# A change to a kernel

A Trainium2 kernel in Tile. Each change is traced through the code before it is run; then its result is given, and at the end why.

## The inputs

From the reference program:

~~~python
kernel_name = 'mk_adj_resnorm_d1_adj_64_67bb22'
def setup_inputs(seed: int = 0):
    np.random.seed(seed)
    _w = jnp.asarray
    def _rec_inputs():
        import jax
        import jax.numpy as jnp
        _gk = jax.random.key(seed)
        x = -0.000929 + 1 * jax.random.normal(jax.random.fold_in(_gk, 1), (8, 2048, 64), jnp.float32)
        _w = (1.0 + jnp.arange(2048, dtype=jnp.float32)) ** -0.5
        _w = _w / _w.mean()
        _pij = jnp.clip(0.00390625 * _w[:, None] * _w[None, :], 0.0, 1.0)
        _a = jax.random.uniform(jax.random.fold_in(_gk, 2), (2048, 2048)) < _pij
        adj = _a.astype(jnp.int32)
        return x, adj
    x, adj = _rec_inputs()
    def _L0_gnn_setup():
        import jax, jax.numpy as jnp
        import numpy as np
        NEG = -1e+16
        LN_EPS = 1e-05
        def _gat_layer(h, mask, b):
            scores = jnp.einsum('...nd,...md->...nm', h, h)
            scores = jnp.where(mask, scores, NEG)
            attn = jax.nn.softmax(scores, axis=-1)
            return jnp.einsum('...nm,...md->...nd', attn, h) + b
        key = jax.random.key(seed)
        ks = jax.random.split(key, 6)
        B, N, C, H, D = (8, 2048, 64, 4, 64)
        x = jax.random.normal(ks[0], (B, N, C), dtype=jnp.float32)
        graph = jax.random.randint(ks[1], (N, N), 0, 2, dtype=jnp.int32)
        bnd_h = float(np.sqrt(6.0 / (C + D)))
        Wh = jax.random.uniform(ks[2], (H, D, C), jnp.float32, -bnd_h, bnd_h)
        bh = jnp.zeros((H, D), jnp.float32)
        bnd_o = float(np.sqrt(6.0 / (H * D + D)))
        Wo = jax.random.uniform(ks[3], (D, H * D), jnp.float32, -bnd_o, bnd_o)
        bo = jnp.zeros((D,), jnp.float32)
        gamma = jnp.ones((D,), jnp.float32)
        beta = jnp.zeros((D,), jnp.float32)
        return {'x': x, 'graph': graph, 'Wh': Wh, 'bh': bh, 'Wo': Wo, 'bo': bo, 'gamma': gamma, 'beta': beta}
    _L0_gnn_all = _L0_gnn_setup()
    _L0_gnn_in = {k: v for k, v in _L0_gnn_all.items() if k in ('Wh', 'bh', 'Wo', 'bo', 'gamma', 'beta', )}
    del _L0_gnn_all
    return {
        "x": x,
        "adj": adj,
        "L0_gnn_Wh": _L0_gnn_in["Wh"],
        "L0_gnn_bh": _L0_gnn_in["bh"],
        "L0_gnn_Wo": _L0_gnn_in["Wo"],
        "L0_gnn_bo": _L0_gnn_in["bo"],
        "L0_gnn_gamma": _L0_gnn_in["gamma"],
        "L0_gnn_beta": _L0_gnn_in["beta"],
    }
~~~

## The kernel

This version passes the check below. Parts that the changes do not touch are left out, as marked.

~~~python
from contextlib import ExitStack
import math
import concourse.bass as bass
import concourse.tile as tile
from concourse import mybir
from concourse.masks import make_identity
from concourse._compat import with_exitstack
F32 = mybir.dt.float32
I32 = mybir.dt.int32
BF16 = mybir.dt.bfloat16
AF = mybir.ActivationFunctionType
OP = mybir.AluOpType
AX = mybir.AxisListType
NEG = -1e16
EPS = 1e-5
SLOPE = 0.2
FMAX = 3.4028234663852886e38
BIG = 1e16
# ... lines 19 to 21 left out
LOG_LOW = -63.0
@with_exitstack
def general_kernel(ctx: ExitStack, tc: tile.TileContext, x, adj, Wh, bh, Wo, bo, gamma, beta, out):
    nc = tc.nc
    B, N, C = x.shape
    H, D, _ = Wh.shape
    P = 128
    NB = N // P
    GI = 2
    GR = GI * P
    NG = NB // GI
    HP = H // 2
    HALF = N // 2
    const = ctx.enter_context(tc.tile_pool(name="const", bufs=1))
    big = ctx.enter_context(tc.tile_pool(name="big", bufs=1))
    epool = ctx.enter_context(tc.tile_pool(name="epool", bufs=4 * GI))
    work = ctx.enter_context(tc.tile_pool(name="work", bufs=1))
    small = ctx.enter_context(tc.tile_pool(name="small", bufs=8))
    psum = ctx.enter_context(tc.tile_pool(name="psum", bufs=2, space=bass.MemoryType.PSUM))
    def slot(dtype, name):
        return epool.tile([P, N], dtype, tag="e", name=name)
    def bank(name):
        return psum.tile([P, 512], F32, tag="t", name=name)
    turn = [0]
    def evacuate(dst, src):
        turn[0] += 1
        if turn[0] % 2:
            nc.scalar.copy(dst, src)
        else:
            nc.vector.tensor_copy(dst, src)
    ident = const.tile([P, P], F32, name="ident")
    make_identity(nc, ident)
    whT = const.tile([P, H * D], F32, name="whT")
    woT = const.tile([P, HP, D], F32, name="woT")
    bh2 = const.tile([P, HP], F32, name="bh2")
    bo2 = const.tile([P, 1], F32, name="bo2")
    gam = const.tile([P, D], F32, name="gam")
    bet = const.tile([P, D], F32, name="bet")
    mhalf = const.tile([P, 2 * GI], F32, name="mhalf")
    nc.gpsimd.memset(mhalf, -0.5)
    xT = {}
    def load_x(bp):
        st = slot(F32, f"x{bp}").rearrange("p (c b d) -> p c b d", b=2, d=C)
        for b2 in range(2):
            nc.sync.dma_start(out=st[:, :, b2, :], in_=x[2 * bp + b2].rearrange("(c p) d -> p c d", p=P))
        return st
    def transpose_x(bp, st):
        xT[bp] = big.tile([P, N], F32, tag="xT", name=f"xT{bp}", bufs=2)
        for c in range(N // 512):
            p = bank(f"px{bp}_{c}")
            for k in range(4):
                nc.tensor.transpose(p[:, k * P:(k + 1) * P],
                                    st[:, 4 * c + k].rearrange("p b d -> p (b d)"), ident)
            evacuate(xT[bp][:, c * 512:(c + 1) * 512], p)
    x0 = load_x(0)
    ws = slot(F32, "ws")
    wst = ws[:, :2 * HP * C].rearrange("p (q r c) -> p q r c", q=HP, r=2)
# ... lines 79 to 82 left out
    with nc.allow_non_contiguous_dma(reason="a few hundred bytes of parameters"):
# ... lines 84 to 86 left out
    nc.gpsimd.dma_start(out=gam, in_=gamma.partition_broadcast(P))
    nc.gpsimd.dma_start(out=bet, in_=beta.partition_broadcast(P))
    pw = bank("pw")
    for q in range(HP):
        nc.tensor.transpose(pw[:, q * P:(q + 1) * P], wst[:, q].rearrange("p r c -> p (r c)"), ident)
        nc.tensor.transpose(pw[:, 256 + q * D:256 + (q + 1) * D], wos[:, q * P:(q + 1) * P], ident[:D, :D])
    nc.vector.tensor_copy(whT, pw[:, :H * D])
    nc.vector.tensor_copy(woT.rearrange("p q d -> p (q d)"), pw[:, 256:256 + HP * D])
    hNs = [big.tile([P, NB, 3, D], F32, name=f"hN{k}") for k in range(2)]
    h2N = big.tile([P, NB, 3, D], F32, name="h2N")
    h2T = big.tile([P, N], F32, name="h2T")
    for t in hNs + [h2N]:
        nc.gpsimd.memset(t[:, :, 1, :], 1.0)
    bias = {}
    def load_mask(r):
        st = slot(I32, f"adj{r}")
        nc.sync.dma_start(out=st, in_=adj[r * P:(r + 1) * P, :])
        diag = st[:, r * P:(r + 1) * P]
        nc.vector.tensor_tensor(diag, diag, ident, OP.add)
        bias[r] = const.tile([P, N], BF16, name=f"bias{r}")
        nc.gpsimd.tensor_scalar(bias[r], st, 0.0, NEG, OP.is_le, OP.mult)
    class Unit:
        def __init__(self, n, bp, b2, hp):
            self.n, self.bp, self.b2, self.hp = n, bp, b2, hp
            self.second = hp is None
            self.E = {}
        def prepare(self):
            if self.second:
                self.hT, self.hN = h2T, h2N
                return
            if self.bp not in xT:
                transpose_x(self.bp, x0)
            n, rows = self.n, slice(self.b2 * C, (self.b2 + 1) * C)
            w = whT[rows, self.hp * P:(self.hp + 1) * P]
            xt = xT[self.bp]
            self.hT = big.tile([P, N], F32, tag="hT", name=f"hT{n}")
            for c in range(N // 512):
                p = bank(f"ph{n}_{c}")
                nc.tensor.matmul(p, w, xt[rows, c * 512:(c + 1) * 512], start=True, stop=True)
                evacuate(self.hT[:, c * 512:(c + 1) * 512], p)
            self.hN = hNs[n % 2]
            for c in range(NB // 4):
                p = bank(f"pn{n}_{c}")
                for k in range(4):
                    m = 4 * c + k
                    nc.tensor.matmul(p[:, k * P:(k + 1) * P], xt[rows, m * P:(m + 1) * P], w,
                                     start=True, stop=True)
                pv = p.rearrange("p (m j d) -> p m j d", m=4, j=2)
                for j in range(2):
                    evacuate(self.hN[:, 4 * c:4 * c + 4, 2 * j, :], pv[:, :, j, :])
        def scores(self, g, step):
            n = self.n
            i, half = divmod(step, 2)
            r = g * GI + i
            if half == 0:
                if r not in bias:
                    load_mask(r)
                for j in range(2):
                    self.E[g, i, j] = (slot(F32, f"e{n}_{g}_{i}_{j}"),
                                       small.tile([P, 2], F32, tag="mx", name=f"mx{n}_{g}_{i}_{j}"))
            ps = [psum.tile([P, HALF], F32, tag="s", name=f"s{n}_{g}_{step}_{j}") for j in range(2)]
            for c in range(HALF // 512):
                for j in range(2):
                    rows = slice(j * D, (j + 1) * D)
                    c0 = half * HALF + c * 512
                    nc.tensor.matmul(ps[j][:, c * 512:(c + 1) * 512], self.hT[rows, r * P:(r + 1) * P],
                                     self.hT[rows, c0:c0 + 512], start=True, stop=True)
            cols = slice(half * HALF, (half + 1) * HALF)
            for j in range(2):
                e, mx = self.E[g, i, j]
                nc.vector.tensor_tensor_reduce(
                    out=e[:, cols], in0=ps[j], in1=bias[r][:, cols], scale=-1.0,
                    scalar=mx[:, 0:1] if half else FMAX, op0=OP.add, op1=OP.min,
                    accum_out=mx[:, half:half + 1])
                if half:
                    nc.scalar.activation(e, e, AF.Exp, bias=mx[:, 1:2], scale=-1.0)
        def values(self, g, between):
            n = self.n
            O = [psum.tile([P, GR], F32, tag=f"o{j}", name=f"o{n}_{g}_{j}", bufs=1) for j in range(2)]
            def turned(m):
                p = bank(f"pt{n}_{g}_{m}")
                for j in range(2):
                    for i in range(GI):
                        k = (j * GI + i) * P
                        nc.tensor.transpose(p[:, k:k + P], self.E[g, i, j][0][:, m * P:(m + 1) * P], ident)
                t = work.tile([P, 512], F32, tag="et", name=f"et{n}_{g}_{m}", bufs=2)
                if m % 8 in (1, 4, 7):
                    nc.vector.tensor_copy(t, p)
                else:
                    nc.scalar.copy(t, p)
                return t
            t = None
            for m in range(NB):
# ... lines 180 to 183 left out
                ahead = turned(m + 1) if m + 1 < NB else None
                for j in range(2):
                    nc.tensor.matmul(O[j], self.hN[:, m, j:j + 2, :].rearrange("p a d -> p (a d)"),
                                     t[:, j * GR:(j + 1) * GR], start=(m == 0), stop=(m == NB - 1))
# ... lines 188 to 192 left out
            rz = work.tile([P, GR], F32, tag="rz", name=f"rz{n}_{g}")
            z = work.tile([P, GR], F32, tag="z", name=f"z{n}_{g}")
            nc.vector.reciprocal(rz[lo], O[0][hi])
            nc.vector.reciprocal(rz[hi], O[1][lo])
            nc.vector.tensor_mul(z[lo], O[0][lo], rz[lo])
            nc.vector.tensor_mul(z[hi], O[1][hi], rz[hi])
            b = bo2 if self.second else bh2[:, self.hp:self.hp + 1]
            nc.vector.tensor_scalar(z, z, b, None, OP.add)
            nc.vector.scalar_tensor_tensor(z, z, SLOPE, z, OP.mult, OP.max)
            return lambda: self.finish(g, z) if self.second else self.project(g, z)
        def project(self, g, z):
            p = bank(f"pp{self.n}_{g}")
            w = woT[:, self.hp, :]
            rows = slice(self.b2 * D, (self.b2 + 1) * D)
            nc.tensor.matmul(p[rows, :GR], w, z, start=True, stop=True)
            for i in range(GI):
                nc.tensor.matmul(p[:, GR + i * D:GR + (i + 1) * D], z[:, i * P:(i + 1) * P], w,
                                 start=True, stop=True)
            hT = h2T[rows, g * GR:(g + 1) * GR]
            hN = h2N[:, g * GI:(g + 1) * GI, 2 * self.b2, :]
            pn = p[:, GR:GR + GI * D].rearrange("p (i d) -> p i d", i=GI)
            if self.hp == 0:
                nc.vector.tensor_copy(hT, p[rows, :GR])
                nc.vector.tensor_copy(hN, pn)
            else:
                nc.vector.tensor_add(hT, hT, p[rows, :GR])
                nc.vector.tensor_add(hN, hN, pn)
        def finish(self, g, z):
            n, K = self.n, 2 * GI
            p = bank(f"pf{n}_{g}")
            for i in range(GI):
                nc.tensor.transpose(p[:, i * P:(i + 1) * P], z[:, i * P:(i + 1) * P], ident)
                r = (g * GI + i) * P
                nc.tensor.transpose(p[:, GR + i * P:GR + (i + 1) * P], xT[self.bp][:, r:r + P], ident)
            rows = p.rearrange("p (s k d) -> p s k d", s=2, d=D)
            y = work.tile([P, K, D], F32, tag="y", name=f"y{n}_{g}", bufs=2)
            def norm(src, tag):
                st = small.tile([P, 4, K], F32, tag="st", name=f"st{n}_{g}_{tag}", bufs=2)
                sq = work.tile([P, K, D], F32, tag="rz", name=f"sq{n}_{g}_{tag}")
                nc.vector.tensor_reduce(st[:, 0, :], src, AX.X, OP.add)
                nc.vector.tensor_scalar(st[:, 0, :], st[:, 0, :], 1.0 / D, None, OP.mult)
                nc.vector.tensor_tensor(y, src, st[:, 0, :].unsqueeze(2).to_broadcast([P, K, D]), OP.subtract)
                nc.vector.tensor_mul(sq, y, y)
                nc.vector.tensor_reduce(st[:, 1, :], sq, AX.X, OP.add)
                nc.vector.tensor_scalar(st[:, 2, :], st[:, 1, :], 1.0 / D, EPS, OP.mult, OP.add)
                nc.gpsimd.tensor_tensor(st[:, 3, :], st[:, 2, :], mhalf, OP.pow)
                nc.vector.tensor_mul(y, y, st[:, 3, :].unsqueeze(2).to_broadcast([P, K, D]))
            norm(rows[:, 0], 0)
            nc.vector.tensor_mul(y, y, gam.unsqueeze(1).to_broadcast([P, K, D]))
            nc.vector.tensor_add(y, y, bet.unsqueeze(1).to_broadcast([P, K, D]))
            nc.vector.tensor_add(y, y, rows[:, 1])
            norm(y, 1)
            yv = y.rearrange("p (i b) d -> p i b d", b=2)
            for b2 in range(2):
                nc.sync.dma_start(
                    out=out[2 * self.bp + b2, g * GR:(g + 1) * GR, :].rearrange("(i p) d -> p i d", p=P),
                    in_=yv[:, :, b2, :])
    units = []
    for bp in range(B // 2):
        for b2 in range(2):
            for hp in range(HP):
                units.append(Unit(len(units), bp, b2, hp))
        units.append(Unit(len(units), bp, 0, None))
    todo = [(u, g) for u in units for g in range(NG)]
    started = False
    rest = None
    xst = None
    for k, (u, g) in enumerate(todo):
        if not started:
            if rest is not None:
                rest()
                rest = None
            if g == 0:
                u.prepare()
            for s in range(2 * GI):
                u.scores(g, s)
        v, gv = todo[k + 1] if k + 1 < len(todo) else (None, 0)
        started = v is not None and not (v.second and gv == 0)
        if started and gv == 0:
            v.prepare()
        if u.second and u.bp + 1 < B // 2:
            if g == NG - 5:
                xst = load_x(u.bp + 1)
            if g == NG - 3:
                transpose_x(u.bp + 1, xst)
        def between(s):
            nonlocal rest
            if started:
                v.scores(gv, s)
            if s == 1 and rest is not None:
                rest()
                rest = None
        rest = u.values(g, between)
    rest()
@with_exitstack
def fast_kernel(ctx: ExitStack, tc: tile.TileContext, x, adj, Wh, bh, Wo, bo, gamma, beta, out, flag):
    nc = tc.nc
    B, N, C = x.shape
    H, D, _ = Wh.shape
    P = 128
    NB = N // P
    W = 512
    NC = N // W
    CB = W // P
# ... lines 297 to 307 stand in the diff
    def slot(shape, dtype, name):
        return epool.tile(shape, dtype, tag="e", name=name)
# ... lines 310 to 329 stand in the diff
    woT = const.tile([P, HP, D], F32, name="woT")
    bhb = const.tile([P, H * D], F32, name="bhb")
# ... lines 332 to 339 stand in the diff
        for h in range(2):
            st = slot([P, NB // 2, 2, C], F32, f"x{bp}_{h}")
            for b2 in range(2):
                nc.sync.dma_start(out=st[:, :, b2, :],
                                  in_=x[2 * bp + b2, h * N // 2:(h + 1) * N // 2].rearrange("(c p) d -> p c d", p=P))
            sts.append(st)
        return sts
    def transpose_x(bp, sts, h):
        if h == 0:
            xT[bp] = big.tile([P, N], F32, tag="xT", name=f"xT{bp}", bufs=1)
        p = spsum(f"px{bp}_{h}")
        for k in range(NB // 2):
            nc.tensor.transpose(p[:, k * P:(k + 1) * P], sts[h][:, k].rearrange("p b d -> p (b d)"), ident)
        nc.scalar.copy(xT[bp][:, h * 1024:(h + 1) * 1024], p)
    x0 = load_x(0)
    ws = slot([P, 1024], F32, "ws")
    wst = ws[:, :2 * HP * C].rearrange("p (q r c) -> p q r c", q=HP, r=2)
    for r in range(2):
        nc.scalar.dma_start(out=wst[:, :, r, :], in_=Wh.rearrange("(q e) d c -> (e d) q c", e=2))
    wos = ws[:D, 512:512 + H * D]
    nc.scalar.dma_start(out=wos, in_=Wo)
    nc.gpsimd.dma_start(out=bhb, in_=bh.rearrange("h d -> (h d)").partition_broadcast(P))
    for r in range(2):
        nc.gpsimd.dma_start(out=bob[:, r, :], in_=bo.partition_broadcast(P))
# ... lines 364 to 393 stand in the diff
    nc.vector.tensor_copy(whT, pw[:, :H * D])
    nc.vector.tensor_copy(woT.rearrange("p q d -> p (q d)"), pw[:, 256:256 + HP * D])
    h2T = {}
    class Unit:
# ... lines 398 to 404 stand in the diff
                if self.second:
                    self.hT = h2T[self.bp]
                    return
                if h == 0:
                    self.hT = big.tile([P, N], F32, tag="hT", name=f"hT{n}")
                rows = slice(self.b2 * C, (self.b2 + 1) * C)
                p = spsum(f"ph{n}_{h}")
                for q in range(2):
                    nc.tensor.matmul(p[:, q * W:(q + 1) * W], whT[rows, self.hp * P:(self.hp + 1) * P],
                                     xT[self.bp][rows, (2 * h + q) * W:(2 * h + q + 1) * W], start=True, stop=True)
                nc.scalar.copy(self.hT[:, h * 1024:(h + 1) * 1024], p)
                return
            if h == 0:
                self.hN = big.tile([P, NB, P], F32, tag="hN", name=f"hN{n}")
            p = spsum(f"pn{n}_{h}")
            for k in range(NB // 2):
                m = h * NB // 2 + k
                nc.tensor.transpose(p[:, k * P:(k + 1) * P], self.hT[:, m * P:(m + 1) * P], ident)
            b = bob.rearrange("p r d -> p (r d)") if self.second else bhb[:, self.hp * P:(self.hp + 1) * P]
            nc.vector.tensor_add(self.hN[:, h * NB // 2:(h + 1) * NB // 2, :], p.rearrange("p (m d) -> p m d", d=P),
                                 b.unsqueeze(1).to_broadcast([P, NB // 2, P]))
        def scores(self, c, m):
            ps = spsum(f"s{self.n}_{c}_{m}")
            for j in range(2):
                rows = slice(j * D, (j + 1) * D)
                nc.tensor.matmul(ps[:, j * W:(j + 1) * W], self.hT[rows, m * P:(m + 1) * P],
                                 self.hT[rows, c * W:(c + 1) * W], start=True, stop=True)
            e = slot([P, 2, W], F32, f"e{self.n}_{c}_{m}")
            nc.vector.tensor_tensor(e, ps.rearrange("p (j i) -> p j i", j=2),
                                    mask[c][:, m, :].unsqueeze(1).to_broadcast([P, 2, W]), OP.subtract)
            nc.scalar.activation(e, e, AF.Exp, bias=shifts[:, 1:2] if self.second else shifts[:, 0:1], scale=1.0)
# ... lines 436 to 498 stand in the diff
                rows = slice(self.b2 * D, (self.b2 + 1) * D)
                nc.tensor.matmul(p[rows, :], woT[:, self.hp, :], z, start=True, stop=True)
                dst = h2T[self.bp][rows, c * W:(c + 1) * W]
                if self.hp == 0:
                    nc.scalar.copy(dst, p[rows, :])
                else:
# ... lines 505 to 544 stand in the diff
        order += firsts[:1]
        if bp and bp < B // 2 - 1:
            order.append((bp - 1, 0, None))
        order += firsts[1:]
    order += [(B // 2 - 2, 0, None), (B // 2 - 1, 0, None)]
    units = [Unit(n, *o) for n, o in enumerate(order)]
    PER = NB // BATCH
    periods = [(u, c, q) for u in units for c in range(NC) for q in range(PER)]
    total = len(periods)
# ... lines 554 to 580 stand in the diff
        now = []
# ... lines 582 to 626 stand in the diff
    nc.sync.dma_start(out=flag, in_=fl)
def gat_kernel(tc: tile.TileContext, x, adj, Wh, bh, Wo, bo, gamma, beta, out):
    nc = tc.nc
    with tc.tile_pool(name="flags", bufs=1, space=bass.MemoryType.DRAM) as pool:
        flag = pool.tile([1, 1], I32, name="flag")
        with tc.manual_schedule():
            fast_kernel(tc, x, adj, Wh, bh, Wo, bo, gamma, beta, out, flag)
        again = nc.values_load(flag, min_val=0, max_val=1)
        with tc.If(again > 0):
            general_kernel(tc, x, adj, Wh, bh, Wo, bo, gamma, beta, out)
_INS = ["x", "adj", "L0_gnn_Wh", "L0_gnn_bh", "L0_gnn_Wo", "L0_gnn_bo", "L0_gnn_gamma", "L0_gnn_beta"]
_OUTS = [((8, 2048, 64), "float32")]
def kernel(**inputs):
    import numpy as _np
    import concourse.bacc as _bacc
    import concourse.tile as _tile
    from concourse import mybir as _mybir
    from concourse.bass_utils import run_bass_kernel_spmd as _run
    nc = _bacc.Bacc("TRN2", target_bir_lowering=False, num_devices=1)
    arrays, args = {}, []
    for name in _INS:
        a = _np.ascontiguousarray(inputs[name])
        arrays[f"in_{name}_dram"] = a
        args.append(nc.dram_tensor(f"in_{name}_dram", a.shape, _mybir.dt.from_np(a.dtype), kind="ExternalInput").ap())
    for i, (shape, dtype) in enumerate(_OUTS):
        dt = _mybir.dt.from_np(_np.dtype(dtype))
        args.append(nc.dram_tensor(f"out_{i}_dram", shape, dt, kind="ExternalOutput").ap())
    with _tile.TileContext(nc) as tc:
        gat_kernel(tc, *args)
    r = _run(nc, [arrays], core_ids=[0])
    got = tuple(r.results[0][f"out_{i}_dram"] for i in range(len(_OUTS)))
    return got[0]
~~~

## The check

Each version is built for the chip and then run in the instruction-level simulator with its race detector on. The run must end, and the outputs must be finite and agree with the reference within bounds. A version can fail by a data race, a semaphore race, a deadlock, NaN or inf, wrong values, a read of memory that it has not written, or a refusal by the build. The simulator fills memory that was never written with NaN and refuses most reads of bytes that still belong to an earlier tile. Tile gives a tile its slot at its first write; tiles of one tag take their slots in the order in which the code first writes them, while other ready work may be reordered; a deadlock over slots is found when the kernel is built.

## Change 1, to the kernel above

~~~diff
--- before.py
+++ after.py
@@ -297,11 +297,12 @@
     HP = H // 2
     BATCH = 4
     K = 2 * CB
+    DIRECT = 3
     const = ctx.enter_context(tc.tile_pool(name="const", bufs=1))
     big = ctx.enter_context(tc.tile_pool(name="big", bufs=2))
-    epool = ctx.enter_context(tc.tile_pool(name="epool", bufs=12))
+    epool = ctx.enter_context(tc.tile_pool(name="epool", bufs=14))
     accs = ctx.enter_context(tc.tile_pool(name="accs", bufs=2))
-    work = ctx.enter_context(tc.tile_pool(name="work", bufs=6))
+    work = ctx.enter_context(tc.tile_pool(name="work", bufs=7))
     small = ctx.enter_context(tc.tile_pool(name="small", bufs=4))
     psum = ctx.enter_context(tc.tile_pool(name="psum", bufs=3, space=bass.MemoryType.PSUM))
     dram = ctx.enter_context(tc.tile_pool(name="scratch", bufs=4, space=bass.MemoryType.DRAM))
@@ -310,20 +311,28 @@
     def spsum(name, dtype=F32):
         n = 2 * W * 4 // mybir.dt.size(dtype)
         return psum.tile([P, n], dtype, tag="s", name=name)
-    def tpsum(name):
-        return psum.tile([P, W], F32, tag="t", name=name, bufs=1)
+    def opsum(name):
+        return psum.tile([P, W], F32, tag="o", name=name, bufs=2)
     def wtile(name):
         return work.tile([P, W], F32, tag="w", name=name)
     ident = const.tile([P, P], F32, name="ident")
     make_identity(nc, ident)
     identb = const.tile([P, P], BF16, name="identb")
     nc.vector.tensor_copy(identb, ident)
-    ones = const.tile([P, D], F32, name="ones")
+    identi = const.tile([P, P], I32, name="identi")
+    nc.vector.tensor_copy(identi, ident)
+    centre = const.tile([P, 2, D], F32, name="centre")
+    nc.vector.tensor_scalar(centre.rearrange("p r d -> p (r d)"), ident, 1.0, None, OP.mult)
+    for r in range(2):
+        half = centre[r * D:(r + 1) * D, r, :]
+        nc.vector.tensor_scalar(half, half, -1.0 / D, None, OP.add)
+    ones = const.tile([P, 32], F32, name="ones")
     nc.gpsimd.memset(ones, 1.0)
-    shifts = const.tile([P, 3], F32, name="shifts")
+    shifts = const.tile([P, 4], F32, name="shifts")
     nc.gpsimd.memset(shifts[:, 0:1], -SHIFT1)
     nc.gpsimd.memset(shifts[:, 1:2], -SHIFT2)
     nc.gpsimd.memset(shifts[:, 2:3], BIG)
+    nc.gpsimd.memset(shifts[:, 3:4], EPS)
     mhalf = const.tile([P, K], F32, name="mhalf")
     nc.gpsimd.memset(mhalf, -0.5)
     whT = const.tile([P, H * D], F32, name="whT")
@@ -332,8 +341,8 @@
     bob = const.tile([P, 2, D], F32, name="bob")
     gam = const.tile([P, D], F32, name="gam")
     bet = const.tile([P, D], F32, name="bet")
-    stat = const.tile([P, 2, 8], F32, name="stat")
-    nc.gpsimd.memset(stat, 0.0)
+    chunks = (B // 2) * (2 * HP + 1) * NC
+    zall = const.tile([P, chunks, 8], F32, name="zall")
     xT = {}
     def load_x(bp):
         sts = []
@@ -364,30 +373,27 @@
     nc.gpsimd.dma_start(out=gam, in_=gamma.partition_broadcast(P))
     nc.gpsimd.dma_start(out=bet, in_=beta.partition_broadcast(P))
     mask = [const.tile([P, NB, W], BF16, name=f"mask{c}") for c in range(NC)]
-    def load_adj(r, h):
-        st = slot([P, N // 2], I32, f"adj{r}_{h}")
-        nc.sync.dma_start(out=st, in_=adj[r * P:(r + 1) * P, h * N // 2:(h + 1) * N // 2])
+    def load_adj(c, g):
+        st = slot([P, CB, 2 * P], I32, f"adj{c}_{g}")
+        nc.sync.dma_start(out=st, in_=adj[c * W:(c + 1) * W, g * 2 * P:(g + 1) * 2 * P].rearrange("(r p) m -> p r m", p=P))
         return st
-    def build_mask(r, h, st):
-        if r // (NB // 2) == h:
-            c0 = r * P - h * N // 2
-            nc.vector.tensor_tensor(st[:, c0:c0 + P], st[:, c0:c0 + P], ident, OP.add)
-        m = slot([P, N // 2], BF16, f"mrow{r}_{h}")
-        if h == 0:
-            nc.scalar.activation(m, st, AF.Relu, bias=shifts[:, 2:3], scale=-BIG)
-        else:
-            nc.vector.tensor_scalar(m, st, 0.0, BIG, OP.is_le, OP.mult)
-        p = spsum(f"pm{r}_{h}", BF16)
-        for k in range(NB // 2):
-            nc.tensor.transpose(p[:, k * P:(k + 1) * P], m[:, k * P:(k + 1) * P], identb)
-        c, i0 = divmod(r * P, W)
-        dst = mask[c][:, h * NB // 2:(h + 1) * NB // 2, i0:i0 + P]
-        src = p[:, :NB // 2 * P].rearrange("p (m i) -> p m i", i=P)
-        if h == 0:
-            nc.vector.tensor_copy(dst, src)
-        else:
-            nc.scalar.copy(dst, src)
-    pw = tpsum("pw")
+    def mask_rows(c, g, st):
+        if g // 2 == c:
+            for k in range(2):
+                r = 2 * (g % 2) + k
+                d = st[:, r, k * P:(k + 1) * P]
+                nc.gpsimd.tensor_tensor(d, d, identi, OP.add)
+        m = work.tile([P, CB, 2 * P], BF16, tag="w", name=f"mrow{c}_{g}")
+        nc.scalar.activation(m, st, AF.Relu, bias=shifts[:, 2:3], scale=-BIG)
+        return m
+    def mask_turn(c, g, m):
+        p = spsum(f"pm{c}_{g}", BF16)
+        for k in range(2):
+            for r in range(CB):
+                i = (k * CB + r) * P
+                nc.tensor.transpose(p[:, i:i + P], m[:, r, k * P:(k + 1) * P], identb)
+        nc.vector.tensor_copy(mask[c][:, 2 * g:2 * g + 2, :], p[:, :2 * W].rearrange("p (k i) -> p k i", k=2))
+    pw = opsum("pw")
     for q in range(HP):
         nc.tensor.transpose(pw[:, q * P:(q + 1) * P], wst[:, q].rearrange("p r c -> p (r c)"), ident)
         nc.tensor.transpose(pw[:, 256 + q * D:256 + (q + 1) * D], wos[:, q * P:(q + 1) * P], ident[:D, :D])
@@ -398,7 +404,7 @@
         def __init__(self, n, bp, b2, hp):
             self.n, self.bp, self.b2, self.hp = n, bp, b2, hp
             self.second = hp is None
-            self.osb, self.rz, self.acc, self.accd, self.O = {}, {}, {}, {}, {}
+            self.terms, self.zt, self.z, self.O = {}, {}, {}, {}
         def prepare(self, part):
             n, h = self.n, part % 2
             if part < 2:
@@ -436,63 +442,61 @@
             return e
         def values(self, c, m, e):
             if m == 0:
-                self.O[c] = psum.tile([P, W], F32, tag="o", name=f"o{self.n}_{c}", bufs=1)
+                self.O[c] = opsum(f"o{self.n}_{c}")
             for j in range(2):
                 nc.tensor.matmul(self.O[c][j * D:(j + 1) * D, :], self.hN[:, m, j * D:(j + 1) * D], e[:, j, :],
                                  start=(m == 0), stop=(m == NB - 1))
-        def add_up(self, c, es):
-            first = c not in self.acc
-            if first:
-                self.acc[c] = accs.tile([P, 2, W], F32, tag="acc", name=f"acc{self.n}_{c}")
-                self.accd[c] = [es[3]]
-                nc.gpsimd.tensor_tensor(self.acc[c], es[0], es[1], OP.add)
-                nc.gpsimd.tensor_tensor(self.acc[c], self.acc[c], es[2], OP.add)
-                return
-            for e in es[:3]:
-                nc.gpsimd.tensor_tensor(self.acc[c], self.acc[c], e, OP.add)
-            if len(self.accd[c]) == 1:
-                held = self.accd[c][0]
-                t = accs.tile([P, 2, W], F32, tag="accd", name=f"accd{self.n}_{c}", bufs=1)
-                nc.vector.tensor_tensor(t, held, es[3], OP.add)
-                self.accd[c] = [t, 2]
+        def add_up(self, c, m, e):
+            if m == 0:
+                self.terms[c] = [e]
+            elif m == 1:
+                acc = accs.tile([P, 2, W], F32, tag="acc", name=f"acc{self.n}_{c}")
+                nc.gpsimd.tensor_tensor(acc, self.terms[c][0], e, OP.add)
+                self.terms[c] = [acc]
+            elif m < NB - DIRECT:
+                acc = self.terms[c][0]
+                nc.gpsimd.tensor_tensor(acc, acc, e, OP.add)
             else:
-                t = self.accd[c][0]
-                nc.vector.tensor_tensor(t, t, es[3], OP.add)
-                self.accd[c][1] += 1
-        def finish0(self, c):
-            self.osb[c] = wtile(f"osb{self.n}_{c}")
-            nc.scalar.copy(self.osb[c], self.O[c])
-            nc.vector.tensor_tensor(self.acc[c], self.acc[c], self.accd[c][0], OP.add)
-        def finish1(self, c):
+                self.terms[c].append(e)
+        def sums(self, c):
             n = self.n
-            pz = tpsum(f"pz{n}_{c}")
-            for j in range(2):
-                nc.tensor.matmul(pz[j * D:(j + 1) * D, :], ones, self.acc[c][:, j, :], start=True, stop=True)
+            pz = spsum(f"pz{n}_{c}")
+            terms = self.terms.pop(c)
+            half = len(terms) // 2
+            for k in range(half):
+                for s in range(2):
+                    for j in range(2):
+                        q = (2 * s + j) * 32
+                        nc.tensor.matmul(pz[q:q + 32, :W], ones, terms[s * half + k][:, j, :],
+                                         start=(k == 0), stop=(k == half - 1), tile_position=(0, q))
             zsb = wtile(f"zsb{n}_{c}")
-            nc.scalar.copy(zsb, pz)
-            self.zt = small.tile([P, 8], F32, tag="zt", name=f"zt{n}_{c}")
+            nc.scalar.copy(zsb, pz[:, :W])
+            zt = small.tile([P, 2, 8], F32, tag="zt", name=f"zt{n}_{c}")
             with nc.allow_non_contiguous_dma(reason="2 KB"):
-                for j in range(2):
-                    nc.sync.dma_start(out=self.zt[j * D:(j + 1) * D, :],
-                                      in_=zsb[j * D:j * D + 1, :].rearrange("o (p k) -> o p k", k=8))
-        def finish2(self, c):
+                for s in range(2):
+                    for j in range(2):
+                        q = (2 * s + j) * 32
+                        nc.sync.dma_start(out=zt[j * D:(j + 1) * D, s, :],
+                                          in_=zsb[q:q + 1, :].rearrange("o (p k) -> o p k", k=8))
+            o5 = wtile(f"o5{n}_{c}")
+            nc.scalar.mul(o5, self.O[c], SLOPE)
+            nc.vector.tensor_tensor(self.O[c], self.O[c], o5, OP.max)
+            self.zt[c] = zt
+        def invert(self, c):
             n = self.n
+            k = n * NC + c
+            nc.vector.tensor_reduce(zall[:, k, :], self.zt.pop(c).rearrange("p s k -> p k s"), AX.X, OP.add)
             rt = small.tile([P, 8], F32, tag="rt", name=f"rt{n}_{c}")
-            nc.vector.reciprocal(rt, self.zt)
-            nc.vector.tensor_tensor(stat[:, 0, :], stat[:, 0, :], self.zt, OP.add)
-            nc.vector.tensor_tensor(stat[:, 1, :], stat[:, 1, :], rt, OP.add)
+            nc.vector.reciprocal(rt, zall[:, k, :])
             rd = dram.tile([2, W], F32, tag="rd", name=f"rd{n}_{c}")
             nc.sync.dma_start(out=rd.rearrange("j (p k) -> (j p) k", k=8), in_=rt)
-            self.rz[c] = wtile(f"rz{n}_{c}")
+            self.z[c] = wtile(f"z{n}_{c}")
             for j in range(2):
-                nc.sync.dma_start(out=self.rz[c][j * D:(j + 1) * D, :], in_=rd[j].partition_broadcast(D))
-        def finish3(self, c):
-            z = self.osb[c]
-            nc.vector.tensor_tensor(z, z, self.rz[c], OP.mult)
-            nc.vector.scalar_tensor_tensor(z, z, SLOPE, z, OP.mult, OP.max)
-        def finish4(self, c):
-            n, z = self.n, self.osb[c]
-            p = tpsum(f"pp{n}_{c}")
+                nc.sync.dma_start(out=self.z[c][j * D:(j + 1) * D, :], in_=rd[j].partition_broadcast(D))
+        def scale(self, c):
+            nc.vector.tensor_tensor(self.z[c], self.O[c], self.z[c], OP.mult)
+        def project(self, c):
+            z, p = self.z[c], self.O[c]
             if not self.second:
                 if self.bp not in h2T:
                     h2T[self.bp] = big.tile([P, N], F32, tag="h2T", name=f"h2T{self.bp}")
@@ -505,40 +509,43 @@
                     nc.vector.tensor_add(dst, dst, p[rows, :])
                 return
             for i in range(CB):
-                nc.tensor.transpose(p[:, i * P:(i + 1) * P], z[:, i * P:(i + 1) * P], ident)
-            rows = p.rearrange("p (k d) -> p k d", d=D)
-            self.y = wtile(f"y{n}_{c}")
-            self.norm(c, rows, 0)
-        def finish5(self, c):
-            if not self.second:
-                return
-            y = self.y.rearrange("p (k d) -> p k d", d=D)
-            nc.vector.tensor_mul(y, y, gam.unsqueeze(1).to_broadcast([P, K, D]))
-            nc.vector.tensor_add(y, y, bet.unsqueeze(1).to_broadcast([P, K, D]))
+                nc.tensor.matmul(p[:, i * P:(i + 1) * P], z[:, i * P:(i + 1) * P],
+                                 centre.rearrange("p r d -> p (r d)"), start=True, stop=True)
+            self.norm1(c, p.rearrange("p (k d) -> p k d", d=D))
+        def rstd(self, c, y, tag):
+            n = self.n
+            st = small.tile([P, 2, K], F32, tag="st", name=f"st{n}_{c}_{tag}")
+            sq = wtile(f"sq{n}_{c}_{tag}").rearrange("p (k d) -> p k d", d=D)
+            nc.scalar.square(sq, y)
+            nc.vector.tensor_reduce(st[:, 0, :], sq, AX.X, OP.add)
+            nc.scalar.activation(st[:, 1, :], st[:, 0, :], AF.Identity, bias=shifts[:, 3:4], scale=1.0 / D)
+            nc.gpsimd.tensor_tensor(st[:, 0, :], st[:, 1, :], mhalf, OP.pow)
+            return st[:, 0, :].unsqueeze(2).to_broadcast([P, K, D])
+        def norm1(self, c, y):
             xr = wtile(f"xr{self.n}_{c}")
             xv = xr.rearrange("p (i b d) -> p i b d", b=2, d=D)
             for b2 in range(2):
                 nc.sync.dma_start(out=xv[:, :, b2, :],
                                   in_=x[2 * self.bp + b2, c * W:(c + 1) * W, :].rearrange("(i p) d -> p i d", p=P))
-            nc.vector.tensor_add(self.y, self.y, xr)
-            self.norm(c, y, 1)
-            yv = self.y.rearrange("p (i b d) -> p i b d", b=2, d=D)
+            nc.vector.tensor_mul(y, y, self.rstd(c, y, 0))
+            nc.vector.tensor_mul(y, y, gam.unsqueeze(1).to_broadcast([P, K, D]))
+            nc.vector.tensor_add(y, y, bet.unsqueeze(1).to_broadcast([P, K, D]))
+            nc.vector.tensor_add(y, y, xr.rearrange("p (k d) -> p k d", d=D))
+            self.xr = xr
+        def norm2(self, c):
+            if not self.second:
+                return
+            y = self.O[c].rearrange("p (k d) -> p k d", d=D)
+            mu = small.tile([P, 2, K], F32, tag="mu", name=f"mu{self.n}_{c}")
+            nc.vector.tensor_reduce(mu[:, 0, :], y, AX.X, OP.add)
+            nc.scalar.mul(mu[:, 1, :], mu[:, 0, :], -1.0 / D)
+            nc.vector.tensor_add(y, y, mu[:, 1, :].unsqueeze(2).to_broadcast([P, K, D]))
+            r = self.rstd(c, y, 1)
+            nc.vector.tensor_mul(self.xr.rearrange("p (k d) -> p k d", d=D), y, r)
+            yv = self.xr.rearrange("p (i b d) -> p i b d", b=2, d=D)
             for b2 in range(2):
                 nc.sync.dma_start(out=out[2 * self.bp + b2, c * W:(c + 1) * W, :].rearrange("(i p) d -> p i d", p=P),
                                   in_=yv[:, :, b2, :])
-        def norm(self, c, src, tag):
-            n = self.n
-            y = self.y.rearrange("p (k d) -> p k d", d=D)
-            st = small.tile([P, 4, K], F32, tag="st", name=f"st{n}_{c}_{tag}")
-            sq = wtile(f"sq{n}_{c}_{tag}").rearrange("p (k d) -> p k d", d=D)
-            nc.vector.tensor_reduce(st[:, 0, :], src, AX.X, OP.add)
-            nc.vector.tensor_scalar(st[:, 0, :], st[:, 0, :], 1.0 / D, None, OP.mult)
-            nc.vector.tensor_tensor(y, src, st[:, 0, :].unsqueeze(2).to_broadcast([P, K, D]), OP.subtract)
-            nc.scalar.square(sq, y)
-            nc.vector.tensor_reduce(st[:, 1, :], sq, AX.X, OP.add)
-            nc.vector.tensor_scalar(st[:, 2, :], st[:, 1, :], 1.0 / D, EPS, OP.mult, OP.add)
-            nc.gpsimd.tensor_tensor(st[:, 3, :], st[:, 2, :], mhalf, OP.pow)
-            nc.vector.tensor_mul(y, y, st[:, 3, :].unsqueeze(2).to_broadcast([P, K, D]))
     order = []
     for bp in range(B // 2):
         firsts = [(bp, b2, hp) for b2 in range(2) for hp in range(HP)]
@@ -554,27 +561,32 @@
     jobs = {}
     def at(t, job):
         jobs.setdefault(t, []).append(job)
-    transpose_x(0, x0, 0)
-    transpose_x(0, x0, 1)
-    raw = {}
-    halves = [(r, h) for r in range(NB) for h in range(2)]
-    AHEAD = 3
-    for k in range(2 * CB):
-        raw[k] = load_adj(*halves[k])
-        if k >= AHEAD:
-            build_mask(*halves[k - AHEAD], raw.pop(k - AHEAD))
-    for part in range(4):
+    pieces = [(c, g) for c in range(NC) for g in range(NB // 2)]
+    raw, rowed = {}, {}
+    AHEAD = 2
+    def mask_job(k):
+        if k < len(pieces):
+            raw[k] = load_adj(*pieces[k])
+        if 0 <= k - AHEAD < len(pieces):
+            rowed[k - AHEAD] = mask_rows(*pieces[k - AHEAD], raw.pop(k - AHEAD))
+        if 0 <= k - AHEAD - 1 < len(pieces):
+            mask_turn(*pieces[k - AHEAD - 1], rowed.pop(k - AHEAD - 1))
+    done = 0
+    for _ in range(AHEAD):
+        mask_job(done)
+        done += 1
+    for h in range(2):
+        transpose_x(0, x0, h)
+    for part in range(2):
         units[0].prepare(part)
-    for k in range(2 * CB, len(halves) + AHEAD):
-        t = (k - 2 * CB) // 2
-        def job(k=k):
-            if k < len(halves):
-                raw[k] = load_adj(*halves[k])
-            build_mask(*halves[k - AHEAD], raw.pop(k - AHEAD))
-        if k - 2 * CB < AHEAD:
-            job()
-        else:
-            at(t - 1, job)
+    for _ in range(3):
+        mask_job(done)
+        done += 1
+    for part in range(2, 4):
+        units[0].prepare(part)
+    for t in range((len(pieces) + AHEAD + 1 - done + 1) // 2):
+        for k in (done + 2 * t, done + 2 * t + 1):
+            at(t, lambda k=k: mask_job(k))
     xst = {}
     es = []
     for t in range(total + 1):
@@ -582,45 +594,44 @@
         if t < total:
             u, c, q = periods[t]
             now = [u.scores(c, q * BATCH + k) for k in range(BATCH)]
+        for job in jobs.pop((t, "mid"), ()):
+            job()
         if t > 0:
             u, c, q = periods[t - 1]
             for k in range(BATCH):
                 u.values(c, q * BATCH + k, es[k])
-            u.add_up(c, es)
+            for k in range(BATCH):
+                u.add_up(c, q * BATCH + k, es[k])
+            if q == PER - 1:
+                at((t + 1, "mid"), lambda u=u, c=c: u.sums(c))
+                at(t + 1, lambda u=u, c=c: u.invert(c))
+                at(t + 2, lambda u=u, c=c: u.scale(c))
+                at(t + 3, lambda u=u, c=c: u.project(c))
+                at(t + 4, lambda u=u, c=c: u.norm2(c))
         es = now
         for job in jobs.pop(t, ()):
             job()
-        if t > 0:
-            if q == PER - 1:
-                last = t + 5
-                for d, f in enumerate((u.finish0, u.finish1, u.finish2, u.finish3, u.finish4, u.finish5)):
-                    if d == 0:
-                        f(c)
-                    else:
-                        at(t + d, lambda f=f, c=c: f(c))
         if t < total:
             u, c, q = periods[t]
             n = u.n + 1
             if n < len(units) and c == 2:
-                v = units[n]
-                if v.second and v.n == len(units) - 1:
-                    pass
-                at(t + 1, lambda v=v, q=q: v.prepare(q))
+                at(t + 1, lambda v=units[n], q=q: v.prepare(q))
             if c == 1 and n < len(units) and units[n].hp == 0 and units[n].b2 == 0:
                 bp = units[n].bp
                 if q == 0:
                     xst[bp] = load_x(bp)
                 elif q >= 2:
                     transpose_x(bp, xst[bp], q - 2)
-    for t in sorted(jobs):
-        for job in jobs[t]:
+    for key in sorted(jobs, key=lambda k: (k[0], 0) if isinstance(k, tuple) else (k, 1)):
+        for job in jobs[key]:
             job()
     tot = small.tile([P, 4], F32, tag="tot", name="tot", bufs=1)
-    nc.vector.tensor_reduce(tot[:, 0:2], stat, AX.X, OP.add)
+    nc.vector.tensor_reduce(tot[:, 0:1], zall.rearrange("p c k -> p (c k)"), AX.X, OP.add)
+    nc.vector.tensor_reduce(tot[:, 1:2], zall.rearrange("p c k -> p (c k)"), AX.X, OP.min)
     nc.vector.tensor_scalar(tot[:, 0:1], tot[:, 0:1], math.exp(LOG_TOP), None, OP.is_lt)
-    nc.vector.tensor_scalar(tot[:, 1:2], tot[:, 1:2], math.exp(-LOG_LOW), None, OP.is_lt)
+    nc.vector.tensor_scalar(tot[:, 1:2], tot[:, 1:2], math.exp(LOG_LOW), None, OP.is_gt)
     nc.vector.tensor_mul(tot[:, 2:3], tot[:, 0:1], tot[:, 1:2])
-    pf = tpsum("pf")
+    pf = opsum("pf")
     nc.tensor.matmul(pf[0:1, 0:1], tot[:, 2:3], ones[:, 0:1], start=True, stop=True)
     fl = small.tile([1, 1], I32, tag="fl", name="fl", bufs=1)
     nc.vector.tensor_scalar(fl, pf[0:1, 0:1], P - 0.5, None, OP.is_lt)
~~~

### Trace

1. The diff in order:
   - Pools: `epool` 12 to 14, `work` 6 to 7, `DIRECT = 3`. PSUM tag `t` goes and tag `o` gets two buffers.
   - Constants: `identi`, `centre`, `ones` [P,32], a fourth column of `shifts`, and `zall` in place of `stat`.
   - Mask: pieces (c, g) of 512 rows by 256 columns, through `mask_rows` and `mask_turn`.
   - `add_up` goes per m; `sums`, `invert`, `scale`, `project`, `norm1` and `norm2` replace `finish0` to `finish5`, much of it in place in `O[c]`.
   - Main loop: `(t, "mid")` jobs and a new prologue. Tail: sum and minimum over `zall`.

2. PSUM space. Tag `s` is 3 x 4096 B, six banks; tag `o` is 2 x 2048 B, two banks. That is eight of eight, and `pw` and `pf` use `opsum`. It fits.

3. SBUF space, bytes per partition.
   - const: 512 + 256 + 512 + 512 + 128 + 32 + 32 + 1024 + 512 + 1024 + 512 + 256 + 256 + 2560 + 65536 = 73664.
   - big: xT 8192, hT, hN and h2T 16384 each = 57344. epool 14 x 4096 = 57344. accs 8192. work 7 x 2048 = 14336.
   - small: zt 256, rt 128, st 256, mu 256, tot and fl 64 = 960.
   - Total 211840, against about 208 KiB = 212992 in the Trainium skill's SBUF page.
   - Because that page says "about", a second measure helps. `general_kernel` holds const 68192, big 69632, epool 65536, work 8192 and small about 384, which is 211936, and it builds. The new total is lower.

4. Mask timing. Is each piece turned before its scores?
   - Job k turns piece k-3. The prologue runs k = 0..4, so pieces 0 and 1 are ready. Scores at t need pieces 2t and 2t+1.
   - The end of t=0 runs k=5,6, giving pieces 2,3 for t=1. At t=7, pieces 14,15 come from k=17,18, run at the end of t=6. The last trip, t=14, runs k=33,34, giving 30,31 for t=15. Every write precedes its read in code order.

5. Mask contents. `st[p, r, m]` is adj[512c+128r+p, 256g+m]. The transpose lands at `(k * CB + r) * P`, and the copy views it as (k, 512) into `mask[c][:, 2g:2g+2, :]`: key on partitions, query 128r+i. For the diagonal, block column 2g+k equals row block 4c+r when g = 2c + g%2, so r = 2(g%2)+k, as written. Int32 plus int32 on GpSimd is legal and exact. ReLU(BIG - BIG*adj) gives BIG or 0, and a diagonal value of 2 clips to 0. The BF16 transposes fill aligned, even runs.

6. Slots of `e` under program order. Can a wait point at later code?
   - Let a chunk close at iteration T. Its e13 to e15 stay held until `sums` at (T+1, "mid"). Scores at T+1 then have 4 new, 4 previous and 3 held, 11, plus 2 x tiles when `load_x` ran at T: 13 of 14.
   - In first-write order, the x tiles are i and i+1, and twelve scores are i+2..i+13. Tile i+14 comes at c=2, q=0, after `transpose_x` at q=2 and q=3. It closes with one slot spare.
   - In the mask phase only two raw pieces are outstanding, so 10 are live.

7. Other tags.
   - `O`: the next chunk starts at T+1 in buffer two; the one after starts at T+5, after `norm2` at T+4.
   - `acc`: two buffers, released at (T+1, "mid"), and the next-but-one is written at T+5.
   - `w`: z lives from T+1 to T+3, with at most four mask rows between. A second-layer chunk takes zsb, o5, z, xr, sq, sq: six, and xr is last read by the output DMA of T+4. No tag waits on later code.

8. Denominators. m=0 stores e0, m=1 makes acc, m=2..12 add, m=13..15 append: four terms, half = 2. Group s sums terms 2s and 2s+1 into partitions q = 0, 32, 64, 96. Would one `start` clear another group's bits? The Trainium skill's PSUM page gives clearing per bank and quadrant, and these are four distinct quadrants. `ones` is [P,32], so all 32 rows of each are written and `zsb` reads no unwritten byte. `tile_position=(0, q)` agrees with the output's start partition.

9. Gather and invert. Each 512-value row becomes 64 x 8 in `zt[j * D:(j + 1) * D, s, :]`, and the reduction over s completes z. k = n*4 + c spans 0..79, and `chunks` = 4*5*4 = 80, so `zall` is fully written before its final reads.

10. Algebra. `o5` is 0.2*O and the max is leaky ReLU before scaling; the reciprocal is positive, so the order commutes. These Vector writes to PSUM are fp32 with one PSUM input, as the PSUM page requires. `scale` multiplies O by the broadcast 1/z into the z tile. `project` then overwrites `O[c]` with `start=True`, after its last read by `scale`; the tracked dependency orders PE after Vector.

11. Normalisation. `centre` is the identity minus 1/64 in each diagonal 64-block: r=0 on rows 0..63, r=1 on rows 64..127; the off-diagonal blocks are zero from `ident`. So z^T times centre gives centred rows. `rstd` forms ss/64 + EPS with `shifts[:, 3:4]`, which is memset, then pow -0.5 on SBUF tiles. gamma, beta and x follow; `norm2` subtracts the mean with -1/D. GpSimd touches no PSUM.

12. Hand-over between units. `project` at T+3 is no later than the old T+4, so `h2T` is complete before the second layer's transposes, with another unit in between. The drain sorts (t, 0) for mid and (t, 1) for plain jobs, the loop's own order; `sums` at total+1 precedes `invert`.

13. Flag. Sum below exp(LOG_TOP) stays, and minimum above exp(-63) replaces a sum of reciprocals. Both are well-defined, and a raised flag would still run the correct general path.

14. Weighing. No fault was met. The riskiest access is the reuse of `O[c]` as max, projection and norm buffer, closed by `opsum` having two buffers and `norm2` at `t + 4` before the third chunk's first matmul at T+5. Remaining doubt lies in the narrow SBUF margin and in the builder's handling of `tile_position` at 96. The forecast is a pass.

Verdict before the run: it passes the check (chance of passing: 84 in 100).

### Result

The version passed the check. It also gave the right result on a Trainium2 chip.

## Why change 1 passed

A near version deadlocked:

~~~text
DeadlockException: Deadlock detected!
Tile e0_1_5_567 (needed by I-568, InstTensorTensor from kernel.py::440) is waiting for a slot of tag 'e' of pool 'epool' (bufs=13); all of that tag's slots are held by adj1_6_465, adj1_7_481, adj2_0_530, adj2_1_544, e0_0_13_438, e0_0_14_444, e0_0_15_450, e0_1_0_500, e0_1_1_506, e0_1_2_512, e0_1_3_518, e0_1_4_561, mrow1_5_546.
Tile pz0_0_582 (needed by I-583, InstMatmult from kernel.py::471) is waiting for a slot of tag 's' of pool 'psum' (bufs=3); all of that tag's slots are held by s0_1_5_564, s0_1_6_570, s0_1_7_576.
If the tiles on a line above must be live at the same time, raise bufs= for their tag or give some of them another tag.
[cut]
~~~

From that version to this one (the hunks that bear on the fault; 3 others are left out):

~~~diff
--- before.py
+++ after.py
@@ -301,5 +301,5 @@
     const = ctx.enter_context(tc.tile_pool(name="const", bufs=1))
     big = ctx.enter_context(tc.tile_pool(name="big", bufs=2))
-    epool = ctx.enter_context(tc.tile_pool(name="epool", bufs=13))
+    epool = ctx.enter_context(tc.tile_pool(name="epool", bufs=14))
     accs = ctx.enter_context(tc.tile_pool(name="accs", bufs=2))
     work = ctx.enter_context(tc.tile_pool(name="work", bufs=7))
@@ -385,5 +384,5 @@
                 d = st[:, r, k * P:(k + 1) * P]
                 nc.gpsimd.tensor_tensor(d, d, identi, OP.add)
-        m = slot([P, CB, 2 * P], BF16, f"mrow{c}_{g}")
+        m = work.tile([P, CB, 2 * P], BF16, tag="w", name=f"mrow{c}_{g}")
         nc.scalar.activation(m, st, AF.Relu, bias=shifts[:, 2:3], scale=-BIG)
         return m
@@ -564,5 +564,5 @@
     pieces = [(c, g) for c in range(NC) for g in range(NB // 2)]
     raw, rowed = {}, {}
-    AHEAD = 4
+    AHEAD = 2
     def mask_job(k):
         if k < len(pieces):
@@ -580,5 +580,5 @@
     for part in range(2):
         units[0].prepare(part)
-    for _ in range(4):
+    for _ in range(3):
         mask_job(done)
         done += 1
~~~

The easiest break was the tag `e` supply at the second scores period of a chunk, since `sums`, which frees three held tiles, is issued only after that period's `scores`. At period 5, e0_0_13 to e0_0_15 are held, e0_1_0 to e0_1_3 await `values`, and e0_1_4 to e0_1_7 must be written: 11 tiles.

`AHEAD = 2` leaves two raw pieces between jobs and `mrow` sits in `work`, so the peak is 13 against `bufs=14`.

The near version kept four raw pieces (adj1_6, adj1_7, adj2_0, adj2_1) and mrow1_5 in the same tag. To hold all of that period's score tiles before `sums`, it needed 16 with 13 slots. The message lists exactly 13 holders: those five, three held tiles and e0_1_0 to e0_1_4. e0_1_5 could not start, so s0_1_5 to s0_1_7 kept all three `s` slots. pz0_0 then had none, although its matmuls are what release the held tiles.

By the same count, 14 slots alone would still fall short of 16, but that does not show a deadlock at this point: with `e0_1_5` written, `s0_1_5` would free an `s` slot for `pz0_0`, whose matmuls release the three held tiles (not run). That a first write waits while all slots of its tag are held comes from the message; which instruction reads each held tile last, and the counts, come from the code.

The trace in hindsight. Step 6 decided it: it counted 11 score tiles plus two x tiles against 14 slots. Its mask-phase clause is false: "only two raw pieces are outstanding, so 10 are live". With two raw pieces, period 5 scores hold 4 new, 4 previous, 3 held and 2 raw, which is 13. This is the very place where the near version deadlocked, and by this count the margin is one slot.
Step 14 ranked the reuse of `O[c]` as riskiest, while the near run shows the `e` supply was the tighter point.
Recounted and right: 211840 and 211936 bytes, the job numbers of step 4, four terms, and 80 chunks.
The pass settles the builder's doubts about space and `tile_position` at 96; the reported chip result supports the values there.

To carry over. When a change holds tiles longer before their reader is issued, count the shared tag at that period with every prefetched piece and staging tile included. Then check whether the releasing instruction needs a slot that the blocked work holds.
